# A change to a kernel

A Trainium2 kernel in raw Bass. Each change is traced through the code before it is run; then its result is given, and at the end why.

## The inputs

From the reference program:

~~~python
kernel_name = 'mk_flamingo_gated_d1_seqx_r8_662c69'
~~~

The reference program's inputs, by name, type and shape:

~~~text
x: float32 [16, 128, 256]
ctx_2048: float32 [16, 128, 256]
g_xattn: float32 [1]
g_ffn: float32 [1]
L0_xattn_Wq: float32 [256, 256]
L0_xattn_bq: float32 [256]
L0_xattn_Wkv: float32 [256, 512]
L0_xattn_bkv: float32 [512]
L0_xattn_Wp: float32 [256, 256]
L0_xattn_bp: float32 [256]
L0_ffn_router_w: float32 [32, 256]
L0_ffn_expert_bias: float32 [32]
L0_ffn_gate_w: float32 [32, 128, 256]
L0_ffn_up_w: float32 [32, 128, 256]
L0_ffn_down_w: float32 [32, 256, 128]
L0_ffn_shared_gate_w: float32 [128, 256]
L0_ffn_shared_up_w: float32 [128, 256]
L0_ffn_shared_down_w: float32 [256, 128]
~~~

## The kernel

This version passes the check below. Parts that the changes do not touch are left out, as marked.

~~~python
from contextlib import ExitStack
import numpy as np
import concourse.bass as bass
from concourse import mybir
ALU = mybir.AluOpType
ACT = mybir.ActivationFunctionType
AX = mybir.AxisListType
F32 = mybir.dt.float32
BF16 = mybir.dt.bfloat16
F16 = mybir.dt.float16
U8 = mybir.dt.uint8
U16 = mybir.dt.uint16
I32 = mybir.dt.int32
U32 = mybir.dt.uint32
P = 128
ROUND = 1.5 * 2.0 ** 23
OFFSET = 1024.0
BIG = float(2 ** 17)
SENT = -3.0e38
LN255 = float(np.log(np.float64(255.0)))
class Queue:
    def __init__(self, eng):
        self.eng, self.passed = eng, {}
    def wait_ge(self, sem, value):
        if value > self.passed.get(id(sem), 0):
            self.passed[id(sem)] = value
            self.eng.wait_ge(sem, value)
class Steps:
    def __init__(self, queue, sem):
        self.queue, self.sem, self.n = queue, sem, 0
    def __call__(self, ins):
        ins.then_inc(self.sem, 1)
        self.n += 1
        self.queue.wait_ge(self.sem, self.n)
class Slots:
    def __init__(self):
        self.n = 0
    def upto(self, n):
        while self.n < n:
            self.n += 1
            yield
def build(nc, io):
    T, D = io["x"].shape
    H, HD = 16, D // 16
    E, K = io["router_wT"].shape[1], 4
    I = io["experts"].shape[1] // (E + 1) // (3 * D // P)
    NT, C = T // P, D // P
    PAIRS = H // 2
    REGION = T + P
    NTILE = (T * K - E) // P + E
    FE = 2 * C * I + D
    U = NT * H
    LAST = NT - 1
    with ExitStack() as ctx:
        scopes = [ctx]
        def sb(name, shape, dt=F32):
            return scopes[-1].enter_context(nc.sbuf_tensor(name, shape, dt))
        def sem(name):
            return ctx.enter_context(nc.semaphore(name))
# ... lines 60 to 68 left out
        before = sb("before", [P, P], BF16)
# ... lines 70 to 85 left out
        ident_b = sb("ident_b", [P, P], BF16)
        gates = sb("gates", [P, 2])
        banks = ctx.enter_context(nc.psum_tensor("banks", [P, 8, 512], F32))
        arena = sb("arena", [P, (NT * H * P + PAIRS * T + NT * D) // 2])
        Q_END, K_END = NT * H * P, NT * H * P + PAIRS * T
        arena_b = arena[:].bitcast(BF16)
        qT = arena_b[:, 0:Q_END].rearrange("p (t h q) -> p t h q", t=NT, h=H)
        kT = arena_b[:, Q_END:K_END].rearrange("p (c t) -> p c t", c=PAIRS)
        v_int = arena_b[:, K_END:K_END + NT * D].rearrange("p (n d) -> p n d", n=NT)
        W = arena[:, 0:(E + 1) * FE].rearrange("p (e f) -> p e f", e=E + 1)
        v_corr = sb("v_corr", [P, NT // 2, D], F16)
        minus_offset = sb("minus_offset", [P, P], F16)
        sq = sb("sq", [P, NT, H])
        neg_sq = sb("neg_sq", [P, NT, H])
        scopes.append(ExitStack())
        wq = sb("wq", [P, C, D])
        wkv = sb("wkv", [P, C, 2 * D])
# ... lines 103 to 105 left out
        vTi = qT[:, NT - 2:NT].rearrange("p t h q -> p t (h q)")
# ... lines 107 to 120 left out
        sk = sb("sk", [P, 2, 2, H])
        vmax = sb("vmax", [P, C])
        sv = sb("sv", [P, C])
        rv = sb("rv", [P, C])
        ones_b = sb("ones_b", [P, 2], BF16)
        scopes.pop().close()
        NB, NW, MR = 4, 3, 8
        words = sb("words", [P, NW, T], U16)
        pT = sb("pT", [P, NB, NT, P], F16)
        hmax = sb("hmax", [P, MR, 4])
        umax = sb("umax", [P, MR])
        nb_t = sb("nb_t", [P, MR])
        nbias = sb("nbias", [P, MR])
        psums = sb("psums", [P, NT, H, 2])
        norm = sb("norm", [P, NT, H])
        heads_out = xn
        bytes_of = words[:].bitcast(U8).rearrange("p b (t two) -> p b t two", two=2)
        word_f16 = words[:].bitcast(F16)
        hT_t = sb("hT_t", [P, C, P])
        stat = sb("stat", [P, 6])
        mean_var = sb("mean_var", [P, 2])
        small = sb("small", [P, 8])
        logit = sb("logit", [P, E])
        relu = sb("relu", [P, E])
# ... lines 145 to 149 left out
        mask_b = sb("mask_b", [P, E], BF16)
        R, NY, NX, NXT, NG = 4, 3, 4, 3, 8
        room = words[:].rearrange("p b t -> p (b t)").bitcast(F32)
        gu = room[:, 0:R * 2 * P].rearrange("p (r f) -> p r f", r=R)
        th = room[:, R * 2 * P:R * 3 * P].rearrange("p (r f) -> p r f", r=R)
        hid = room[:, R * 3 * P:R * 4 * P].rearrange("p (r f) -> p r f", r=R)
        y_sb = room[:, R * 4 * P:R * 4 * P + NY * D].rearrange("p (r f) -> p r f", r=NY)
        hidT = arena[:, (E + 1) * FE:(E + 1) * FE + R * P].rearrange("p (r f) -> p r f", r=R)
        room2 = pT[:].rearrange("p b n t -> p (b n t)").bitcast(F32)
        xg = room2[:, 0:NX * D].rearrange("p (r f) -> p r f", r=NX)
        xgT = room2[:, NX * D:(NX + NXT) * D].rearrange("p (r c t) -> p r c t", r=NXT, c=C)
        moved_f = room2[:, (NX + NXT) * D:(NX + NXT) * D + NT * K * E]
        moved = moved_f.rearrange("p (n k e) -> p n k e", n=NT, k=K)
# ... lines 163 to 189 left out
        def bank(k):
            return banks[:, k, :]
# ... lines 192 to 203 left out
        vsum_mm, vsum_read, vsum_done = sem("vsum_mm"), sem("vsum_read"), sem("vsum_done")
        wp_scaled, q_ready, words_filled, ones_b_made = sem("wp_scaled"), sem("q_ready"), sem("words_filled"), sem("ones_b_made")
        q_zero2 = sem("q_zero2")
        max_mm, max_out, max_unit, bias_half, bias_out = sem("max_mm"), sem("max_out"), sem("max_unit"), sem("bias_half"), sem("bias_out")
        exp_mm, exp_out, heads_mm = sem("exp_mm"), sem("exp_out"), sem("heads_mm")
        p_turned = [sem(f"p_turned{n}") for n in range(NB)]
        total_out, inverse_out, scale_out, heads_out_ok = sem("total_out"), sem("inverse_out"), sem("scale_out"), sem("heads_out_ok")
        fillers = sem("fillers")
        heads_turned, hT_out, attn_mm = sem("heads_turned"), sem("hT_out"), sem("attn_mm")
        mean_out, half_bits1, rstd_out, x2_normed = sem("mean_out"), sem("half_bits1"), sem("rstd_out"), sem("x2_normed")
        x2_turned, x2T_out, logit_mm, logit_out = sem("x2_turned"), sem("x2T_out"), sem("logit_mm"), sem("logit_out")
        relu_out, minus_abs, exp_small, plus_two, inverse2 = sem("relu_out"), sem("minus_abs"), sem("exp_small"), sem("plus_two"), sem("inverse2")
        soft_out, half_bits2, choose_out, top_out, top4_out = sem("soft_out"), sem("half_bits2"), sem("choose_out"), sem("top_out"), sem("top4_out")
# ... lines 217 to 229 left out
        yg_in = [sem(f"yg_in{n}") for n in range(NG)]
        row_added, out_st = sem("row_added"), sem("out_st")
        pe, dve, act, pool, sp = (Queue(e) for e in (nc.tensor, nc.vector, nc.scalar, nc.gpsimd, nc.sync))
        vstep, pstep = Steps(dve, dve_step), Steps(pool, pool_step)
        ITEMS = [("k", g) for g in range(NT // 2)] + [("q", g) for g in range(NT // 2)]
        NI = len(ITEMS)
        LAG_X, LAG_V = 3, 6
        EARLY = 6
        TILES = [("shared", t) for t in range(EARLY)] + [("expert", g) for g in range(NTILE)] + \
                [("shared", t) for t in range(EARLY, NT)]
        LAGS = 7
        ADD_BEHIND = 3
        def item_bank(n):
            return (n + 2) % 4
        def item_out_of_act(n, m):
            return 2 * n + m + 1 if n < NI // 2 else NI + 3 * (n - NI // 2) + 2 + m
        def tiles_until(j, kind):
            return sum(k == kind for k, _ in TILES[:max(j, 0)])
        def tensor_turn_x():
            for g in range(NT // 2):
                k = g % 2
                pe.wait_ge(ident_made, 3)
                pe.wait_ge(x_normed, 2 * g + 2)
                pe.wait_ge(xT_out, g - 1)
                for c in range(C):
                    for n in range(2):
                        ins = nc.tensor.transpose(bank(k)[:, (2 * c + n) * P:(2 * c + n + 1) * P],
                                                  xn[:, 2 * g + n, c * P:(c + 1) * P], ident[:])
                ins.then_inc(x_turned, 1)
        def tensor_project(n):
            what, g = ITEMS[n]
            k = item_bank(n)
            row, w, src = (1, wkv, cT) if what == "k" else (0, wq, xT)
            pe.wait_ge(w_in, 64)
            pe.wait_ge(ones_made, 1)
            if what == "k":
                pe.wait_ge(ctx_in, 16)
            else:
                pe.wait_ge(xT_out, g + 1)
            if k < 2 and n < 4:
                pe.wait_ge(xT_out, NT // 2 - 1 + k)
            pe.wait_ge(item_read, n - 3)
            for m in range(2):
                o = bank(k)[:, m * D:(m + 1) * D]
                for c in range(C):
                    nc.tensor.matmul(o, src[:, c, (2 * g + m) * P:(2 * g + m + 1) * P], w[:, c, 0:D], start=(c == 0), stop=False)
                ins = nc.tensor.matmul(o, ones[:], rows[:, row * D:(row + 1) * D], start=False, stop=True)
            ins.then_inc(item_mm, 1)
        def tensor_project_v():
            for c in range(C):
                for t in range(T // 512):
                    n = c * (T // 512) + t
                    k = 6 + t % 2
                    pe.wait_ge(gate_out, 2)
                    pe.wait_ge(v_out, n - 1)
                    for d in range(C):
                        ins = nc.tensor.matmul(bank(k), wkv[:, d, D + c * P:D + (c + 1) * P],
                                               cT[:, d, t * 512:(t + 1) * 512], start=(d == 0), stop=(d == C - 1))
                    ins.then_inc(v_mm, 1)
        def tensor_turn_v(g):
            pe.wait_ge(v_rounded, 1)
            pe.wait_ge(v_int_out, g - 1)
            tb = bank(6 + g % 2).bitcast(BF16)
            for n in range(4):
                for c in range(C):
                    ins = nc.tensor.transpose(tb[:, (2 * n + c) * P:(2 * n + c + 1) * P],
                                              vTi[:, c, (4 * g + n) * P:(4 * g + n + 1) * P], ident_b[:])
            ins.then_inc(v_turned, 1)
        def tensor_sum_v(g):
            k = 6 + g % 2
            pe.wait_ge(ones_b_made, 1)
            pe.wait_ge(v_int_out, NT // 4)
            pe.wait_ge(vsum_read, g - 1)
            for n in range(4):
                ins = nc.tensor.matmul(bank(k)[0:2, (n // 2) * D:(n // 2 + 1) * D], ones_b[:], v_int[:, 4 * g + n, :],
                                       start=(n % 2 == 0), stop=(n % 2 == 1))
            ins.then_inc(vsum_mm, 1)
        def tensor_turn_item(n):
            for m in range(2):
                pe.wait_ge(item_cut, n + 1)
                if n > 0:
                    pe.wait_ge(item_out_act, item_out_of_act(n - 1, m))
                if m == 1:
                    pe.wait_ge(item_out_dve, n - NI // 2)
                tb = bank(4 + m).bitcast(BF16)
                for pair in range(PAIRS):
                    ins = nc.tensor.transpose(tb[:, pair * P:(pair + 1) * P],
                                              q4[:, n % 2, m, 2 * pair:2 * pair + 2, :, :].rearrange("p h s d -> p (h s d)"),
                                              ident_b[:])
                ins.then_inc(item_turned, 1)
        def tensor_setup():
# ... lines 321 to 323 left out
            nc.tensor.matmul(bank(6)[:, 0:2], ones[:], rows[:, 3 * D:3 * D + 2], start=True, stop=True)
            nc.tensor.matmul(bank(6)[:, 2:2 + E], ones[:], eb[:], start=True, stop=True).then_inc(gate_mm, 1)
            for n in range(2):
                tensor_project(n)
            tensor_turn_x()
            tensor_project_v()
            for n in range(NI):
                if n + 2 < NI:
                    tensor_project(n + 2)
                if 2 <= n < 2 + NT // 4:
                    tensor_turn_v(n - 2)
                if 2 + NT // 4 <= n < 2 + NT // 2:
                    tensor_sum_v(n - 2 - NT // 4)
                if n > 0:
                    tensor_turn_item(n - 1)
            tensor_turn_item(NI - 1)
        def score(out, u, k0):
            t, h = divmod(u, H)
            return nc.tensor.matmul(out, qT[:, t, h, :], kT[:, h // 2, k0:k0 + 512], start=True, stop=True)
        def tensor_scores_max(u, m):
            j = 4 * u + m
            pe.wait_ge(max_out, j - 1)
            score(bank(j % 2), u, m * 512).then_inc(max_mm, 1)
        def tensor_scores_exp(u, half):
            j = 2 * u + half
            pe.wait_ge(exp_out, j - 1)
            for m in range(2):
                ins = score(bank(3 + 2 * (j % 2) + m), u, (2 * half + m) * 512)
            ins.then_inc(exp_mm, 1)
        def tensor_heads(u, half):
            t, h = divmod(u, H)
            cols = slice(h * HD, (h + 1) * HD)
            pe.wait_ge(p_turned[u % NB], 16 * (u // NB + 1))
            pe.wait_ge(heads_out_ok, t)
            for kt in range(half * NT // 2, (half + 1) * NT // 2):
                ins = nc.tensor.matmul(bank(7)[:, cols], pT[:, u % NB, kt, :], v_int[:, kt, cols],
                                       start=(kt == 0), stop=(kt == NT - 1))
                if kt % 2 == 0:
                    nc.tensor.matmul(bank(7)[:, cols], minus_offset[:], v_corr[:, kt // 2, cols], start=False, stop=False)
            if half == 1:
                ins.then_inc(heads_mm, 1)
        def tensor_after(t):
            s, ts = Slots(), slice(t * P, (t + 1) * P)
            yield from s.upto(2)
            pe.wait_ge(heads_out_ok, t + 1)
            pe.wait_ge(logit_out, t)
            for c in range(C):
                ins = nc.tensor.transpose(half_a[:, c * P:(c + 1) * P], heads_out[:, t, c * P:(c + 1) * P], ident[:])
            ins.then_inc(heads_turned, 1)
            yield from s.upto(6)
            pe.wait_ge(hT_out, t + 1)
            pe.wait_ge(wp_scaled, 1)
            nc.tensor.matmul(half_a, hT_t[:, 0, :], wp[:, 0, :], start=True, stop=False)
            yield from s.upto(7)
            nc.tensor.matmul(half_a, hT_t[:, 1, :], wp[:, 1, :], start=False, stop=False)
            yield from s.upto(8)
            nc.tensor.matmul(half_a, ones[:], rows[:, 2 * D:3 * D], start=False, stop=True).then_inc(attn_mm, 1)
            yield from s.upto(28)
            pe.wait_ge(x2_normed, t + 1)
            for c in range(C):
                ins = nc.tensor.transpose(half_a[:, c * P:(c + 1) * P], xn[:, t, c * P:(c + 1) * P], ident[:])
            ins.then_inc(x2_turned, 1)
            yield from s.upto(32)
            pe.wait_ge(x2T_out, t + 1)
            for c in range(C):
                ins = nc.tensor.matmul(half_a[:, 0:E], x2T[:, c, ts], wr[:, c, :], start=(c == 0), stop=(c == C - 1))
            ins.then_inc(logit_mm, 1)
            yield from s.upto(72)
            if t < LAST:
                pe.wait_ge(mask_out, t + 1)
            else:
                pe.wait_ge(mask_out, LAST)
                pe.wait_ge(mask_last, 1)
            pe.wait_ge(keys_raw, t)
            nc.tensor.matmul(half_b[:, 0:E], before[:], mask_b[:], start=True, stop=False)
            nc.tensor.matmul(half_b[:, 0:E], ones_sq[:], load[:], start=False, stop=True).then_inc(rank_mm, 1)
        def tensor_attention():
            pe.wait_ge(item_out_act, item_out_of_act(NI - 1, 1))
            pe.wait_ge(item_out_dve, NI // 2)
            pe.wait_ge(vsum_done, NT // 4)
            pe.wait_ge(iota_made, 8)
            after = []
            def slot():
                for a in after[::-1]:
                    next(a, None)
            for i in range(U + LAG_V):
                a, v = i - LAG_X, i - LAG_V
                for half in range(2):
                    if i < U:
                        tensor_scores_max(i, 2 * half)
                    if 0 <= a < U:
                        tensor_scores_exp(a, half)
                    slot()
                    if i < U:
                        tensor_scores_max(i, 2 * half + 1)
                    if v >= 0:
                        tensor_heads(v, half)
                    if half == 0:
                        slot()
                if v >= 0 and v % H == H - 1:
                    after = after[-1:] + [tensor_after(v // H)]
                slot()
            return slot
        def tensor_experts(slot):
            pe.wait_ge(max_out, 4 * U)
            pe.wait_ge(exp_out, 2 * U)
            for n in range(NB):
                pe.wait_ge(p_turned[n], 16 * (U // NB))
            pe.wait_ge(heads_out_ok, NT)
            expert_of = {}
            def turn_rows(j):
                kind, g = TILES[j]
                if kind != "expert":
                    return
                pe.wait_ge(xg_in[g % NX], 16 * (g // NX + 1))
                pe.wait_ge(t_copy, g - 1)
                for c in range(C):
                    ins = nc.tensor.transpose(bank(j % 2)[:, c * P:(c + 1) * P], xg[:, g % NX, c * P:(c + 1) * P], ident[:])
                ins.then_inc(t_turn, 1)
            def turn_hidden(j):
                pe.wait_ge(t_hid, j + 1)
                pe.wait_ge(t_hcopy, j - 1)
                nc.tensor.transpose(bank(4 + j % 2)[:, 0:P], hid[:, j % R, :], ident[:]).then_inc(t_hturn, 1)
            def gate_up(j):
                kind, t = TILES[j]
# ... lines 449 to 459 left out
            def name_expert(j):
                kind, g = TILES[j]
                if kind == "shared":
                    pe.wait_ge(expert_in[0], 16)
                    expert_of[j] = 0
                else:
                    pe.wait_ge(expert_in[0], 16 * ((E + 2) // 2))
                    pe.wait_ge(expert_in[1], 16 * ((E + 1) // 2))
                    pe.wait_ge(expert_out, 1)
                    expert_of[j] = nc.tensor.value_load(expert_i[0:1, g:g + 1], min_val=1, max_val=E)
            def down(j):
                kind, g = TILES[j]
                pe.wait_ge(t_hcopy, j + 1)
                pe.wait_ge(t_out, tiles_until(j - 1, "expert"))
                pe.wait_ge(t_shared, tiles_until(j - 1, "shared"))
                w = W[:, bass.ds(expert_of.pop(j), 1), 2 * C * I:FE].rearrange("p o f -> p (o f)")
                nc.tensor.matmul(bank(6 + j % 2)[:, 0:D], hidT[:, j % R, :], w, start=True, stop=True).then_inc(t_down, 1)
            def tiles(start, stop, beside):
                for i in range(start, stop + LAGS - 1):
                    for lag, part in ((0, turn_rows), (5, turn_hidden), (2, gate_up), (1, name_expert), (6, down)):
                        if start <= i - lag < stop:
                            part(i - lag)
                    beside()
            def slots():
                for _ in range(12):
                    slot()
# ... lines 486 to 514 left out
        def vector_quantise(n):
            what, g = ITEMS[n]
            b = n % 2
            x = quant[b]
            ps = bank(item_bank(n)).rearrange("p (n h d) -> p n h d", n=2, h=H)
            s = sk[:, b] if what == "k" else sq[:, 2 * g:2 * g + 2, :]
            scale = 1.0 if what == "k" else 0.25
            dve.wait_ge(item_mm, n + 1)
            dve.wait_ge(item_cut, n - 1)
            vstep(nc.vector.tensor_reduce(amax[:], ps, AX.X, ALU.max, apply_absolute_value=True))
            vstep(nc.vector.tensor_scalar(s, amax[:], scale / 127.0, 1e-8, ALU.mult, ALU.max))
            vstep(nc.vector.reciprocal(rec[:], s))
            if scale != 1.0:
                vstep(nc.vector.tensor_scalar(rec[:], rec[:], scale, None, ALU.mult))
            nc.vector.tensor_tensor(x, ps, rec[:].unsqueeze(3).broadcast_to([P, 2, H, HD]), ALU.mult).then_inc(item_read, 1)
            dve.wait_ge(item_read, n + 1)
            vstep(nc.vector.tensor_scalar(x, x, 127.0, -127.0, ALU.min, ALU.max))
            if what == "q":
                dve.wait_ge(item_turned, 2 * (n - 1))
                x = q4[:, b, :, :, 0, :]
            nc.vector.tensor_scalar(x, quant[b], ROUND, ROUND, ALU.add, ALU.subtract).then_inc(item_whole, 1)
        def vector_quantise_v():
            dve.wait_ge(v_out, C * T // 512)
            vstep(nc.vector.tensor_reduce(vmax[:], vT, AX.X, ALU.max, apply_absolute_value=True))
            vstep(nc.vector.tensor_scalar(sv[:], vmax[:], 1.0 / 127.0, 1e-8, ALU.mult, ALU.max))
            vstep(nc.vector.reciprocal(rv[:], sv[:]))
            for c in range(C):
                ins = nc.vector.tensor_scalar(vT[:, c, :], vT[:, c, :], rv[:, c:c + 1], 127.0, ALU.mult, ALU.min)
            vstep(ins)
            vstep(nc.vector.tensor_scalar(vT, vT, -127.0, ROUND, ALU.max, ALU.add))
            dve.wait_ge(zero_made, 1)
            nc.vector.tensor_scalar(vTi, vT, ROUND, None, ALU.subtract).then_inc(v_rounded, 1)
            dve.wait_ge(late_in, 48)
            for c in range(C):
                ins = nc.vector.tensor_scalar(wp[:, c, :], wp[:, c, :], sv[:, c:c + 1], None, ALU.mult)
            ins.then_inc(wp_scaled, 1)
        def vector_sum_v(g):
            sums = bank(6 + g % 2)[0:2, :]
            dve.wait_ge(ident_made, 3)
            dve.wait_ge(zero_made, 2)
            dve.wait_ge(slots_zero, 16)
            dve.wait_ge(vsum_mm, g + 1)
            vstep(nc.vector.tensor_copy(vs_hi, sums))
            nc.vector.tensor_tensor(vs_lo, sums, vs_hi, ALU.subtract).then_inc(vsum_read, 1)
            dve.wait_ge(vsum_read, g + 1)
            vstep(nc.vector.tensor_scalar(vs_lo, vs_lo, ident[0:2, 1:2], None, ALU.mult))
            nc.vector.scalar_tensor_tensor(out=v_corr[0:2, 2 * g:2 * g + 2, :].rearrange("p n d -> p (n d)"),
                                           in0=vs_hi, scalar=ident[0:2, 0:1], in1=vs_lo,
                                           op0=ALU.mult, op1=ALU.add).then_inc(vsum_done, 1)
            dve.wait_ge(vsum_done, g + 1)
        def vector_turn_item(n):
            what, g = ITEMS[n]
            if what == "q":
                dve.wait_ge(item_turned, 2 * n + 2)
                dve.wait_ge(q_zero2, 1)
                nc.vector.tensor_copy(qT[64:P, 2 * g + 1, 1:H:2, :],
                                      bank(5).bitcast(BF16).rearrange("p (c t) -> p c t", c=PAIRS)[64:P]).then_inc(item_out_dve, 1)
        def vector_setup():
            vstep(nc.vector.memset(q4[:], 0.0))
            nc.vector.memset(ones_b[:], 1.0).then_inc(ones_b_made, 1)
            vector_layer_norm()
            for n in range(NI):
                vector_quantise(n)
                if n == 1:
                    vector_quantise_v()
                if 2 + NT // 4 <= n < 2 + NT // 2:
                    vector_sum_v(n - 2 - NT // 4)
                if n > 0:
                    vector_turn_item(n - 1)
            vector_turn_item(NI - 1)
            dve.wait_ge(item_whole, NI)
            nc.vector.tensor_scalar(neg_sq[:], sq[:], -1.0, None, ALU.mult).then_inc(q_ready, 1)
        def vector_max(u, m):
            j = 4 * u + m
            dve.wait_ge(max_mm, j + 1)
            dve.wait_ge(bias_out, u // 2 - MR // 2 + 1)
            nc.vector.tensor_reduce(hmax[:, u % MR, m:m + 1], bank(j % 2), AX.X, ALU.max).then_inc(max_out, 1)
        def vector_max_units(u):
            two = slice(u % MR, u % MR + 2)
            dve.wait_ge(max_out, 4 * u + 8)
            nc.vector.tensor_reduce(umax[:, two], hmax[:, two, :], AX.X, ALU.max).then_inc(max_unit, 1)
        def vector_inverse(t):
            n = norm[:, t, :]
            dve.wait_ge(total_out, t + 1)
            nc.vector.reciprocal(n, n).then_inc(inverse_out, 1)
        def vector_norm(t):
            dve.wait_ge(scale_out, t + 1)
            dve.wait_ge(heads_mm, t * H + H)
            nc.vector.tensor_tensor(heads_out[:, t, :].rearrange("p (h d) -> p h d", h=H),
                                    bank(7)[:, 0:D].rearrange("p (h d) -> p h d", h=H),
                                    norm[:, t, :].unsqueeze(2).broadcast_to([P, H, HD]), ALU.mult).then_inc(heads_out_ok, 1)
        def newton(alu, step, x, y, t1):
            step(alu.tensor_tensor(t1, y, y, ALU.mult))
            step(alu.tensor_tensor(t1, t1, x, ALU.mult))
            yield
            step(alu.tensor_scalar(t1, t1, -0.5, 1.5, ALU.mult, ALU.add))
            step(alu.tensor_tensor(y, y, t1, ALU.mult))
            yield
        def first_root(alu, step, y):
            step(alu.tensor_scalar(y.bitcast(I32), y.bitcast(I32), -1.0, float(0x5f3759df), ALU.mult, ALU.add))
# ... lines 615 to 740 left out
            def slot():
                for a in after[::-1]:
                    next(a, None)
# ... lines 744 to 827 left out
            yield
            nc.vector.tensor_reduce(share[:], moved, AX.X, ALU.add).then_inc(share_out, 1)
            dve.wait_ge(share_out, 1)
        def vector_experts(slot):
            dve.wait_ge(exp_out, 2 * U)
            for n in range(NB):
                dve.wait_ge(p_turned[n], 16 * (U // NB))
            dve.wait_ge(heads_mm, U)
            vstep(nc.vector.tensor_scalar(half_gate[:], gates[:, 1:2], 0.5, None, ALU.mult))
            def hidden_copy(j):
                dve.wait_ge(t_hturn, j + 1)
                dve.wait_ge(t_down, j - R + 1)
                nc.vector.tensor_copy(hidT[:, j % R, :], bank(4 + j % 2)[:, 0:P]).then_inc(t_hcopy, 1)
            def clip(j):
                b = (0 if j < EARLY else 2) + j % 2
                dve.wait_ge(t_gu, j + 1)
                dve.wait_ge(t_tanh, j - R + 1)
                dve.wait_ge(t_hid, j - R + 1)
                nc.vector.tensor_scalar(gu[:, j % R, :], bank(b)[:, 0:2 * I], 7.0, -7.0, ALU.min, ALU.max).then_inc(t_clip, 1)
            def hidden(j):
                q = j % R
                dve.wait_ge(t_tanh, j + 1)
                dve.wait_ge(t_hturn, j - R + 1)
                nc.vector.scalar_tensor_tensor(out=hid[:, q, :], in0=th[:, q, :], scalar=1.0, in1=gu[:, q, 0:I],
                                               op0=ALU.add, op1=ALU.mult).then_inc(t_gate, 1)
                dve.wait_ge(t_gate, j + 1)
                nc.vector.tensor_tensor(hid[:, q, :], hid[:, q, :], gu[:, q, I:2 * I], ALU.mult).then_inc(t_hid, 1)
            def shared_add(j):
                kind, t = TILES[j]
                if kind == "shared":
                    dve.wait_ge(t_down, j + 1)
                    nc.vector.scalar_tensor_tensor(out=x_sb[:, t, :], in0=bank(6 + j % 2)[:, 0:D], scalar=half_gate[:],
                                                   in1=x_sb[:, t, :], op0=ALU.mult, op1=ALU.add).then_inc(t_shared, 1)
            def add_row(m):
                t, k = divmod(m, K)
                dve.wait_ge(yg_in[m % NG], 16 * (m // NG + 1))
                dve.wait_ge(row_added, m)
                dve.wait_ge(t_shared, t + 1)
                nc.vector.scalar_tensor_tensor(out=x_sb[:, t, :], in0=yg[:, m % NG, :], scalar=share[:, t, k:k + 1],
                                               in1=x_sb[:, t, :], op0=ALU.mult, op1=ALU.add).then_inc(row_added, 1)
            def tiles(start, stop, beside):
                for i in range(start, stop + LAGS - 1):
                    for lag, part in ((5, hidden_copy), (2, clip), (3, hidden), (6, shared_add)):
                        if start <= i - lag < stop:
                            part(i - lag)
                    beside(i)
            def slots(i):
                for _ in range(12):
                    slot()
            tiles(0, EARLY, slots)
            vector_find_tiles()
            places, added = vector_places(), [0]
            stored_from = EARLY + NTILE - 1 + LAGS - 1
            def beside(i):
                next(places, None)
                if i >= stored_from:
                    added[0] += 2
                    for m in range(max(added[0] - 2 - ADD_BEHIND, 0), max(added[0] - ADD_BEHIND, 0)):
                        add_row(m)
            tiles(EARLY, len(TILES), beside)
            for m in range(max(added[0] - ADD_BEHIND, 0), NT * K):
                add_row(m)
        def scalar_loads():
            nc.scalar.dma_start(cT[:], io["ctxT"].rearrange("(c p) t -> p c t", p=P)).then_inc(ctx_in, 16)
            nc.scalar.dma_start(wp[:], io["wp"].rearrange("(c p) d -> p c d", p=P)).then_inc(late_in, 16)
            nc.scalar.dma_start(wr[:], io["router_wT"].rearrange("(c p) e -> p c e", p=P)).then_inc(late_in, 16)
            nc.scalar.dma_start(eb[:], io["expert_bias"]).then_inc(late_in, 16)
        def scalar_fill(n):
            what, g = ITEMS[n]
            b = n % 2
            if what == "k":
                hi, mid = q4[:, b, :, :, 0, :], q4[:, b, :, :, 1, :]
                act.wait_ge(k_full, n + 1)
                act.wait_ge(item_turned, 2 * (n - 1))
                nc.scalar.copy(hi, kfull[b]).then_inc(k_hi, 1)
                act.wait_ge(k_rest, n + 1)
                nc.scalar.copy(mid, quant[b]).then_inc(k_mid, 1)
# ... lines 905 to 918 left out
        def scalar_setup():
# ... lines 920 to 929 left out
            for c in range(C):
                for t in range(T // 512):
                    act.wait_ge(v_mm, c * (T // 512) + t + 1)
                    act.wait_ge(x_turned, NT // 2)
                    nc.scalar.activation(vT[:, c, t * 512:(t + 1) * 512], bank(6 + t % 2), ACT.Identity,
                                         bias=bv[:, c:c + 1]).then_inc(v_out, 1)
            for n in range(NI):
                if 2 <= n < 2 + NT // 4:
                    g = n - 2
                    act.wait_ge(v_turned, g + 1)
                    nc.scalar.copy(v_int[:, 4 * g:4 * g + 4, :],
                                   bank(6 + g % 2).bitcast(BF16).rearrange("p (n d) -> p n d", n=4)).then_inc(v_int_out, 1)
# ... lines 942 to 945 left out
        def scalar_exp(u, half):
            t, h = divmod(u, H)
            j = 2 * u + half
            b0 = 3 + 2 * (j % 2)
            act.wait_ge(exp_mm, j + 1)
            act.wait_ge(bias_out, u // 2 + 1)
            if u >= NW:
                act.wait_ge(p_turned[(u - NW) % NB], 16 * ((u - NW) // NB + 1))
            nc.scalar.activation(bytes_of[:, u % NW, half * (T // 2):(half + 1) * (T // 2), 0:1],
                                 banks[:, b0:b0 + 2, :].rearrange("p m (n o) -> p (m n) o", o=1), ACT.Exp,
                                 bias=nbias[:, u % MR:u % MR + 1], scale=sq[:, t, h:h + 1],
                                 accum_out=psums[:, t, h, half:half + 1]).then_inc(exp_out, 1)
        def scalar_after(t):
            s, ts = Slots(), slice(t * P, (t + 1) * P)
            yield from s.upto(3)
            act.wait_ge(heads_turned, t + 1)
            nc.scalar.copy(hT_t[:].rearrange("p c t -> p (c t)"), half_a).then_inc(hT_out, 1)
            yield from s.upto(29)
            act.wait_ge(x2_turned, t + 1)
            nc.scalar.copy(x2T[:, :, ts], half_a.rearrange("p (c t) -> p c t", c=C)).then_inc(x2T_out, 1)
            yield from s.upto(36)
            act.wait_ge(minus_abs, t + 1)
            nc.scalar.activation(w2[:], w1[:], ACT.Exp).then_inc(exp_small, 1)
        def scalar_attention():
            after = []
            def slot():
                for a in after[::-1]:
                    next(a, None)
            act.wait_ge(words_filled, 1)
            for i in range(U + LAG_V):
                a, v = i - LAG_X, i - LAG_V
# ... lines 977 to 982 left out
                if v >= 0 and v % H == H - 1:
                    after = after[-1:] + [scalar_after(v // H)]
                slot()
            return slot
        def scalar_experts(slot):
            for n in range(NB):
                act.wait_ge(p_turned[n], 16 * (U // NB))
            act.wait_ge(heads_mm, U)
            def copy_rows(j):
                kind, g = TILES[j]
                if kind == "expert":
                    act.wait_ge(t_turn, g + 1)
                    act.wait_ge(t_gu, EARLY + g - NXT + 1)
                    nc.scalar.copy(xgT[:, g % NXT].rearrange("p c t -> p (c t)"), bank(j % 2)[:, 0:D]).then_inc(t_copy, 1)
            def gate(j):
                act.wait_ge(t_clip, j + 1)
                act.wait_ge(t_gate, j - R + 1)
                nc.scalar.activation(th[:, j % R, :], gu[:, j % R, 0:I], ACT.Tanh, scale=0.5).then_inc(t_tanh, 1)
            def out(j):
                kind, g = TILES[j]
                if kind == "expert":
                    act.wait_ge(t_down, j + 1)
                    act.wait_ge(y_st[g % NY], 16 * (g // NY))
                    nc.scalar.copy(y_sb[:, g % NY, :], bank(6 + j % 2)[:, 0:D]).then_inc(t_out, 1)
            def tiles(start, stop, slots):
                for i in range(start, stop + LAGS - 1):
                    for lag, part in ((0, copy_rows), (2, gate), (6, out)):
                        if start <= i - lag < stop:
                            part(i - lag)
                    for _ in range(slots):
                        slot()
            tiles(0, EARLY, 12)
            tiles(EARLY, len(TILES), 0)
# ... lines 1016 to 1040 left out
        def gpsimd_fill(n):
            what, g = ITEMS[n]
            b = n % 2
            x = quant[b]
            hi, mid, lo = (q4[:, b, :, :, j, :] for j in range(3))
            pool.wait_ge(item_whole, n + 1)
            if what == "q":
                nc.gpsimd.tensor_copy(mid, hi)
                nc.gpsimd.tensor_copy(lo, hi).then_inc(item_cut, 1)
                return
            nc.gpsimd.tensor_tensor(kfull[b], x, sk[:, b].unsqueeze(3).broadcast_to([P, 2, H, HD]), ALU.mult).then_inc(k_full, 1)
            pool.wait_ge(k_hi, n + 1)
            nc.gpsimd.tensor_tensor(x, kfull[b], hi, ALU.subtract).then_inc(k_rest, 1)
            pool.wait_ge(k_mid, n + 1)
            nc.gpsimd.tensor_tensor(lo, x, mid, ALU.subtract).then_inc(item_cut, 1)
        def gpsimd_setup():
            gpsimd_constants()
            for n in range(NI):
                if n == 1 + NT // 4:
                    pool.wait_ge(v_turned, NT // 4)
                    nc.gpsimd.memset(vTi, 0.0).then_inc(q_zero2, 1)
                gpsimd_fill(n)
            pool.wait_ge(item_turned, 2 * NI)
            pool.wait_ge(item_mm, NI)
            nc.gpsimd.memset(words[:], 0x6400).then_inc(words_filled, 1)
            nc.gpsimd.memset(choose[:], SENT).then_inc(fillers, 1)
            nc.gpsimd.memset(top4[:], SENT).then_inc(fillers, 1)
        def gpsimd_bias(u):
            t, h = divmod(u, H)
            two = slice(u % MR, u % MR + 2)
            pool.wait_ge(max_unit, u // 2 + 1)
            pool.wait_ge(exp_out, 2 * (u + 1 - MR) + 2)
            pool.wait_ge(q_ready, 1)
            nc.gpsimd.tensor_tensor(nb_t[:, two], umax[:, two], neg_sq[:, t, h:h + 2], ALU.mult).then_inc(bias_half, 1)
            pool.wait_ge(bias_half, u // 2 + 1)
            nc.gpsimd.tensor_scalar(nbias[:, two], nb_t[:, two], LN255, None, ALU.add).then_inc(bias_out, 1)
        def gpsimd_total(t):
            pool.wait_ge(exp_out, 2 * (t * H + H))
            nc.gpsimd.tensor_tensor(norm[:, t, :], psums[:, t, :, 0], psums[:, t, :, 1], ALU.add).then_inc(total_out, 1)
            pool.wait_ge(inverse_out, t + 1)
            nc.gpsimd.tensor_scalar(norm[:, t, :], norm[:, t, :], 1e-8, None, ALU.max).then_inc(scale_out, 1)
        def gpsimd_after(t):
            s = Slots()
# ... lines 1084 to 1151 left out
        def gpsimd_attention():
            after = []
            def slot():
                for a in after[::-1]:
                    next(a, None)
            for i in range(U + LAG_V):
                v = i - LAG_V
                slot()
                if v >= 0 and v % H == H - 1:
                    gpsimd_total(v // H)
                slot()
                slot()
                if i < U and i % 2 == 1:
                    gpsimd_bias(i - 1)
                if v >= 0 and v % H == H - 1:
                    after = after[-1:] + [gpsimd_after(v // H)]
                slot()
            return slot
        def gpsimd_experts(slot):
            for _ in range(12 * (EARLY + LAGS - 1)):
                slot()
            def fetch(g):
                pool.wait_ge(t_turn, g - NX + 1)
                pool.wait_ge(x_norm_st, 16 * NT)
                pool.wait_ge(rows_out, 1)
                nc.gpsimd.indirect_dma_start(
                    out=xg[:, g % NX, :], out_offset=None, in_=io["x_norm"],
                    in_offset=bass.IndirectOffsetOnAxis(ap=rows_i[:, g:g + 1].bitcast(U32), axis=0)).then_inc(xg_in[g % NX], 16)
# ... lines 1180 to 1195 left out
        def sync_setup():
            nc.sync.dma_start(x_sb[:], io["x"].rearrange("(n p) d -> p n d", p=P)).then_inc(x_in, 16)
            nc.sync.dma_start(wq[:], io["wq"].rearrange("(c p) d -> p c d", p=P)).then_inc(w_in, 16)
            nc.sync.dma_start(wkv[:], io["wkv"].rearrange("(c p) d -> p c d", p=P)).then_inc(w_in, 16)
            nc.sync.dma_start(rows[:], io["rows"]).then_inc(w_in, 16)
            nc.sync.dma_start(bv[:], io["bv"]).then_inc(w_in, 16)
            sp.wait_ge(zero_made, 2)
            nc.sync.dma_start(io["slots"].rearrange("(p n) o -> p (n o)", p=P), spare[:, 0:E * REGION // P]).then_inc(slots_zero, 16)
        def sync_weights(n):
            nc.sync.dma_start(W[:, n, :], io["experts"][:, n * FE:(n + 1) * FE]).then_inc(expert_in[n % 2], 16)
        def sync_attention():
            asked = 0
            stored = 0
            for i in range(U + LAG_V):
                a, v = i - LAG_X, i - LAG_V
                if 0 <= a < U:
                    sp.wait_ge(exp_out, 2 * a + 2)
                    if a >= NB:
                        sp.wait_ge(heads_mm, a - NB + 1)
                    nc.sync.dma_start_transpose(pT[:, a % NB, :, :], word_f16[:, a % NW, :]).then_inc(p_turned[a % NB], 16)
                    over = a // H
                    if over > 0 and a % 4 in (1, 3) and a % H > LAG_X and asked <= E and (asked + 1) * FE * 4 <= over * H * P * 2:
                        sp.wait_ge(exp_mm, 2 * over * H)
                        sp.wait_ge(max_mm, 4 * over * H)
                        sync_weights(asked)
                        asked += 1
# ... lines 1222 to 1225 left out
        def sync_x_norm(t):
            sp.wait_ge(x2_normed, t + 1)
            nc.sync.dma_start(io["x_norm"][t * P:(t + 1) * P, :], xn[:, t, :]).then_inc(x_norm_st, 16)
        def sync_experts(asked, stored):
            sp.wait_ge(max_mm, 4 * U)
            sp.wait_ge(exp_mm, 2 * U)
            sp.wait_ge(heads_mm, U)
            for n in range(asked, E + 1):
                sync_weights(n)
# ... lines 1235 to 1243 left out
        def tensor_program():
            tensor_setup()
            tensor_experts(tensor_attention())
        def vector_program():
            vector_setup()
            vector_experts(vector_attention())
        def scalar_program():
            scalar_setup()
            scalar_experts(scalar_attention())
        def gpsimd_program():
            gpsimd_setup()
            gpsimd_experts(gpsimd_attention())
        def sync_program():
            sync_setup()
            sync_experts(*sync_attention())
# ... lines 1259 to 1263 left out
def kernel(x, ctx_2048, g_xattn, g_ffn, L0_xattn_Wq, L0_xattn_bq, L0_xattn_Wkv, L0_xattn_bkv, L0_xattn_Wp,
# ... lines 1265 to 1269 left out
    D = x.shape[-1]
# ... lines 1271 to 1291 left out
    io = {k: nc.dram_tensor(f"in_{k}", a.shape, mybir.dt.from_np(a.dtype), kind="ExternalInput").ap()
          for k, a in arrays.items()}
    T = arrays["x"].shape[0]
    io["out"] = nc.dram_tensor("out_y", (T, D), F32, kind="ExternalOutput").ap()
    E, K = arrays["router_wT"].shape[1], 4
    io["slots"] = nc.dram_tensor("slots", (E * (T + 128), 1), F32, kind="Internal").ap()
    io["x_norm"] = nc.dram_tensor("x_norm", (T, D), F32, kind="Internal").ap()
    io["y_rows"] = nc.dram_tensor("y_rows", (((T * K - E) // 128 + E) * 128, D), F32, kind="Internal").ap()
# ... lines 1300 to 1303 left out
~~~

## The check

Each version is built for the chip and then run in the instruction-level simulator with its race detector on. The run must end, and the outputs must be finite and agree with the reference within bounds. A version can fail by a data race, a semaphore race, a deadlock, NaN or inf, wrong values, a read of memory that it has not written, or a refusal by the build. The simulator fills memory that was never written with NaN and refuses most reads of bytes that still belong to an earlier tile. The race detector takes semaphore waits and drains, with what follows from them, as order. Queue order serves between TensorE's matmuls and transposes, except in the row-tile case below; on another engine it does not order a compute instruction's write after an earlier compute instruction's read, whatever the distance. It also counts as data races, when nothing orders them, two engines on one PSUM bank and 32-partition quadrant, reads included; two matmuls from different row tiles of one tiling mode into one bank and quadrant; and two Pool instructions in which different Q7 cores both read or both write the same 16 partitions, the cores being counted from each operand's start partition. A wait on an engine's compute instruction covers its earlier compute instructions. Most reads of SBUF or PSUM bytes last written under another tensor's name are refused, padding included.

## Change 1, to the kernel above

~~~diff
--- before.py
+++ after.py
@@ -93,7 +93,7 @@
         kT = arena_b[:, Q_END:K_END].rearrange("p (c t) -> p c t", c=PAIRS)
         v_int = arena_b[:, K_END:K_END + NT * D].rearrange("p (n d) -> p n d", n=NT)
         W = arena[:, 0:(E + 1) * FE].rearrange("p (e f) -> p e f", e=E + 1)
-        v_corr = sb("v_corr", [P, NT // 2, D], F16)
+        v_corr = sb("v_corr", [P, NT // 4 + 1, D], F16)
         minus_offset = sb("minus_offset", [P, P], F16)
         sq = sb("sq", [P, NT, H])
         neg_sq = sb("neg_sq", [P, NT, H])
@@ -124,9 +124,12 @@
         rv = sb("rv", [P, C])
         ones_b = sb("ones_b", [P, 2], BF16)
         scopes.pop().close()
-        NB, NW, MR = 4, 3, 8
-        words = sb("words", [P, NW, T], U16)
-        pT = sb("pT", [P, NB, NT, P], F16)
+        NB, NW, NU, MR = 5, 3, 3, 8
+        WIDE, PACKED = NT // 2, NT // 4
+        CHUNKS = WIDE + PACKED
+        words = sb("words", [P, NW, CHUNKS * P], U16)
+        pT = sb("pT", [P, NB, CHUNKS, P], F16)
+        pU = sb("pU", [P, NU, PACKED, 2, P], BF16)
         hmax = sb("hmax", [P, MR, 4])
         umax = sb("umax", [P, MR])
         nb_t = sb("nb_t", [P, MR])
@@ -134,7 +137,9 @@
         psums = sb("psums", [P, NT, H, 2])
         norm = sb("norm", [P, NT, H])
         heads_out = xn
-        bytes_of = words[:].bitcast(U8).rearrange("p b (t two) -> p b t two", two=2)
+        wide_bytes = words[:, :, 0:WIDE * P].bitcast(U8).rearrange("p b (t two) -> p b t two", two=2)
+        packed_bytes = words[:, :, WIDE * P:CHUNKS * P].bitcast(U8)
+        turned_bytes = pT[:, :, WIDE:CHUNKS, :].bitcast(U8).rearrange("p b c (q two) -> p b c two q", two=2)
         word_f16 = words[:].bitcast(F16)
         hT_t = sb("hT_t", [P, C, P])
         stat = sb("stat", [P, 6])
@@ -153,7 +158,8 @@
         gu = room[:, 0:R * 2 * P].rearrange("p (r f) -> p r f", r=R)
         th = room[:, R * 2 * P:R * 3 * P].rearrange("p (r f) -> p r f", r=R)
         hid = room[:, R * 3 * P:R * 4 * P].rearrange("p (r f) -> p r f", r=R)
-        y_sb = room[:, R * 4 * P:R * 4 * P + NY * D].rearrange("p (r f) -> p r f", r=NY)
+        room3 = pU[:].rearrange("p b c two t -> p (b c two t)").bitcast(F32)
+        y_sb = room3[:, 0:NY * D].rearrange("p (r f) -> p r f", r=NY)
         hidT = arena[:, (E + 1) * FE:(E + 1) * FE + R * P].rearrange("p (r f) -> p r f", r=R)
         room2 = pT[:].rearrange("p b n t -> p (b n t)").bitcast(F32)
         xg = room2[:, 0:NX * D].rearrange("p (r f) -> p r f", r=NX)
@@ -207,6 +213,7 @@
         max_mm, max_out, max_unit, bias_half, bias_out = sem("max_mm"), sem("max_out"), sem("max_unit"), sem("bias_half"), sem("bias_out")
         exp_mm, exp_out, heads_mm = sem("exp_mm"), sem("exp_out"), sem("heads_mm")
         p_turned = [sem(f"p_turned{n}") for n in range(NB)]
+        p_unpacked = sem("p_unpacked")
         total_out, inverse_out, scale_out, heads_out_ok = sem("total_out"), sem("inverse_out"), sem("scale_out"), sem("heads_out_ok")
         fillers = sem("fillers")
         heads_turned, hT_out, attn_mm = sem("heads_turned"), sem("hT_out"), sem("attn_mm")
@@ -233,12 +240,18 @@
         vstep, pstep = Steps(dve, dve_step), Steps(pool, pool_step)
         ITEMS = [("k", g) for g in range(NT // 2)] + [("q", g) for g in range(NT // 2)]
         NI = len(ITEMS)
-        LAG_X, LAG_V = 3, 6
+        LAG_X, LAG_U, LAG_V = 3, 6, 7
         EARLY = 6
         TILES = [("shared", t) for t in range(EARLY)] + [("expert", g) for g in range(NTILE)] + \
                 [("shared", t) for t in range(EARLY, NT)]
         LAGS = 7
         ADD_BEHIND = 3
+        def keys_of(kt):
+            if kt < NT // 2:
+                return slice(kt * P, (kt + 1) * P)
+            c, two = divmod(kt - NT // 2, 2)
+            start = T // 2 + 2 * c * P + two
+            return slice(start, start + 2 * P - 1, 2)
         def item_bank(n):
             return (n + 2) % 4
         def item_out_of_act(n, m):
@@ -293,7 +306,7 @@
             for n in range(4):
                 for c in range(C):
                     ins = nc.tensor.transpose(tb[:, (2 * n + c) * P:(2 * n + c + 1) * P],
-                                              vTi[:, c, (4 * g + n) * P:(4 * g + n + 1) * P], ident_b[:])
+                                              vTi[:, c, keys_of(4 * g + n)], ident_b[:])
             ins.then_inc(v_turned, 1)
         def tensor_sum_v(g):
             k = 6 + g % 2
@@ -332,7 +345,7 @@
                     tensor_project(n + 2)
                 if 2 <= n < 2 + NT // 4:
                     tensor_turn_v(n - 2)
-                if 2 + NT // 4 <= n < 2 + NT // 2:
+                if 2 + NT // 4 <= n < 2 + 3 * NT // 8:
                     tensor_sum_v(n - 2 - NT // 4)
                 if n > 0:
                     tensor_turn_item(n - 1)
@@ -350,18 +363,24 @@
             for m in range(2):
                 ins = score(bank(3 + 2 * (j % 2) + m), u, (2 * half + m) * 512)
             ins.then_inc(exp_mm, 1)
-        def tensor_heads(u, half):
+        def tensor_heads_wide(u):
             t, h = divmod(u, H)
             cols = slice(h * HD, (h + 1) * HD)
             pe.wait_ge(p_turned[u % NB], 16 * (u // NB + 1))
             pe.wait_ge(heads_out_ok, t)
-            for kt in range(half * NT // 2, (half + 1) * NT // 2):
-                ins = nc.tensor.matmul(bank(7)[:, cols], pT[:, u % NB, kt, :], v_int[:, kt, cols],
-                                       start=(kt == 0), stop=(kt == NT - 1))
+            for kt in range(WIDE):
+                nc.tensor.matmul(bank(7)[:, cols], pT[:, u % NB, kt, :], v_int[:, kt, cols], start=(kt == 0), stop=False)
                 if kt % 2 == 0:
                     nc.tensor.matmul(bank(7)[:, cols], minus_offset[:], v_corr[:, kt // 2, cols], start=False, stop=False)
-            if half == 1:
-                ins.then_inc(heads_mm, 1)
+        def tensor_heads_packed(u):
+            h = u % H
+            cols = slice(h * HD, (h + 1) * HD)
+            pe.wait_ge(p_unpacked, 2 * u + 2)
+            for c in range(PACKED):
+                for two in range(2):
+                    ins = nc.tensor.matmul(bank(7)[:, cols], pU[:, u % NU, c, two, :], v_int[:, WIDE + 2 * c + two, cols],
+                                           start=False, stop=(c == PACKED - 1 and two == 1))
+            ins.then_inc(heads_mm, 1)
         def tensor_after(t):
             s, ts = Slots(), slice(t * P, (t + 1) * P)
             yield from s.upto(2)
@@ -400,7 +419,7 @@
         def tensor_attention():
             pe.wait_ge(item_out_act, item_out_of_act(NI - 1, 1))
             pe.wait_ge(item_out_dve, NI // 2)
-            pe.wait_ge(vsum_done, NT // 4)
+            pe.wait_ge(vsum_done, NT // 8)
             pe.wait_ge(iota_made, 8)
             after = []
             def slot():
@@ -416,8 +435,10 @@
                     slot()
                     if i < U:
                         tensor_scores_max(i, 2 * half + 1)
-                    if v >= 0:
-                        tensor_heads(v, half)
+                    if v >= 0 and half == 0:
+                        tensor_heads_wide(v)
+                    if v >= 0 and half == 1:
+                        tensor_heads_packed(v)
                     if half == 0:
                         slot()
                 if v >= 0 and v % H == H - 1:
@@ -428,7 +449,7 @@
             pe.wait_ge(max_out, 4 * U)
             pe.wait_ge(exp_out, 2 * U)
             for n in range(NB):
-                pe.wait_ge(p_turned[n], 16 * (U // NB))
+                pe.wait_ge(p_turned[n], 16 * len(range(n, U, NB)))
             pe.wait_ge(heads_out_ok, NT)
             expert_of = {}
             def turn_rows(j):
@@ -577,7 +598,7 @@
                 vector_quantise(n)
                 if n == 1:
                     vector_quantise_v()
-                if 2 + NT // 4 <= n < 2 + NT // 2:
+                if 2 + NT // 4 <= n < 2 + 3 * NT // 8:
                     vector_sum_v(n - 2 - NT // 4)
                 if n > 0:
                     vector_turn_item(n - 1)
@@ -831,7 +852,7 @@
         def vector_experts(slot):
             dve.wait_ge(exp_out, 2 * U)
             for n in range(NB):
-                dve.wait_ge(p_turned[n], 16 * (U // NB))
+                dve.wait_ge(p_turned[n], 16 * len(range(n, U, NB)))
             dve.wait_ge(heads_mm, U)
             vstep(nc.vector.tensor_scalar(half_gate[:], gates[:, 1:2], 0.5, None, ALU.mult))
             def hidden_copy(j):
@@ -951,7 +972,8 @@
             act.wait_ge(bias_out, u // 2 + 1)
             if u >= NW:
                 act.wait_ge(p_turned[(u - NW) % NB], 16 * ((u - NW) // NB + 1))
-            nc.scalar.activation(bytes_of[:, u % NW, half * (T // 2):(half + 1) * (T // 2), 0:1],
+            out = wide_bytes[:, u % NW, :, 0:1] if half == 0 else packed_bytes[:, u % NW, :].unsqueeze(2)
+            nc.scalar.activation(out,
                                  banks[:, b0:b0 + 2, :].rearrange("p m (n o) -> p (m n) o", o=1), ACT.Exp,
                                  bias=nbias[:, u % MR:u % MR + 1], scale=sq[:, t, h:h + 1],
                                  accum_out=psums[:, t, h, half:half + 1]).then_inc(exp_out, 1)
@@ -986,7 +1008,7 @@
             return slot
         def scalar_experts(slot):
             for n in range(NB):
-                act.wait_ge(p_turned[n], 16 * (U // NB))
+                act.wait_ge(p_turned[n], 16 * len(range(n, U, NB)))
             act.wait_ge(heads_mm, U)
             def copy_rows(j):
                 kind, g = TILES[j]
@@ -1062,7 +1084,7 @@
                 gpsimd_fill(n)
             pool.wait_ge(item_turned, 2 * NI)
             pool.wait_ge(item_mm, NI)
-            nc.gpsimd.memset(words[:], 0x6400).then_inc(words_filled, 1)
+            nc.gpsimd.memset(words[:, :, 0:WIDE * P], 0x6400).then_inc(words_filled, 1)
             nc.gpsimd.memset(choose[:], SENT).then_inc(fillers, 1)
             nc.gpsimd.memset(top4[:], SENT).then_inc(fillers, 1)
         def gpsimd_bias(u):
@@ -1074,6 +1096,11 @@
             nc.gpsimd.tensor_tensor(nb_t[:, two], umax[:, two], neg_sq[:, t, h:h + 2], ALU.mult).then_inc(bias_half, 1)
             pool.wait_ge(bias_half, u // 2 + 1)
             nc.gpsimd.tensor_scalar(nbias[:, two], nb_t[:, two], LN255, None, ALU.add).then_inc(bias_out, 1)
+        def gpsimd_unpack(u, part):
+            mine = slice(part * PACKED // 2, (part + 1) * PACKED // 2)
+            pool.wait_ge(p_turned[u % NB], 16 * (u // NB + 1))
+            pool.wait_ge(heads_mm, u - NU + 1)
+            nc.gpsimd.tensor_copy(pU[:, u % NU, mine, :, :], turned_bytes[:, u % NB, mine, :, :]).then_inc(p_unpacked, 1)
         def gpsimd_total(t):
             pool.wait_ge(exp_out, 2 * (t * H + H))
             nc.gpsimd.tensor_tensor(norm[:, t, :], psums[:, t, :, 0], psums[:, t, :, 1], ALU.add).then_inc(total_out, 1)
@@ -1159,10 +1186,14 @@
                 slot()
                 if v >= 0 and v % H == H - 1:
                     gpsimd_total(v // H)
+                if 0 <= i - LAG_U < U:
+                    gpsimd_unpack(i - LAG_U, 0)
                 slot()
                 slot()
                 if i < U and i % 2 == 1:
                     gpsimd_bias(i - 1)
+                if 0 <= i - LAG_U < U:
+                    gpsimd_unpack(i - LAG_U, 1)
                 if v >= 0 and v % H == H - 1:
                     after = after[-1:] + [gpsimd_after(v // H)]
                 slot()
~~~

### Trace

1. Hunks in order.
- `v_corr`: 8 rows of D become 5.
- `NB` 4→5, `NU=3`, `WIDE=8`, `PACKED=4`, `CHUNKS=12`; `words`, `pT` resized; `pU` (BF16) added.
- `bytes_of` becomes `wide_bytes`, `packed_bytes`, `turned_bytes`.
- `y_sb` moves from `words` to `pU` (`room3`).
- Semaphore `p_unpacked`; `LAG_U=6`, `LAG_V` 6→7; `keys_of`.
- `tensor_turn_v` uses `keys_of`; `tensor_sum_v` and `vector_sum_v` run for two groups; `vsum_done` wait 4→2.
- `tensor_heads` splits into wide and packed, bank 7.
- End waits on `p_turned[n]` become `16 * len(range(n, U, NB))`.
- `scalar_exp` output by half; the `words` memset covers the wide part.
- `gpsimd_unpack` added, called twice per trip.

2. Sizes. `T // 512` loops, `ctx_2048` and two 512-column scores per half give T=2048, NT=16. C=2 and H=16 give D=256, HD=16, U=256. `gu` slots of 2P columns take `bank(b)[:, 0:2 * I]`, so I=128, FE=768. `W` plus `hidT` must fit the arena of 26624 fp32: (E+1)·768+512 allows E up to 33.

3. Does `v_corr` still hold what is read? Heads read `v_corr[:, kt // 2]` for kt=0..7: rows 0..3. `vector_sum_v` at g=0,1 writes `2 * g:2 * g + 2`: rows 0..3. Row 4 is unused there. The wait on `slots_zero` before writing `v_corr` suggests that `spare` views it; E·17 fp32 at E=32 is 544, against 512 for four rows and 640 for five. The definition of `spare` is left out, but the extra row has this plausible use.

4. Aliases. `words` per partition: 3·1536·2 = 9216 B = 2304 fp32; gu, th and hid end at 2048. `pU`: 3·4·2·128·2 = 6144 B = 1536 fp32; `y_sb` needs 768. `pT`: 5·12·128·2 = 15360 B = 3840 fp32; `room2` needs 7·256 + 64·E, 3840 at E=32. That is an exact fit. Other views in lines 163 to 189 are left out. Net growth is 6144−3072−1024−1536 = 512 B.

5. Does the byte order agree? `packed_bytes` holds keys 1024..2047 consecutively, so word j holds keys 1024+2j and 1024+2j+1. The transpose puts word c·128+p at partition p, chunk 8+c. `turned_bytes[..., two, q]` at partition p is therefore key 1024+256c+2p+two. `keys_of(8+2c+two)` starts at 1024+256c+two with step 2: the same key. For kt=15 the start is 1793 and the stop 2048, giving 128 elements inside the range. `v_int[:, WIDE + 2 * c + two]` carries that index. The orders agree for c=0, two=0 and c=3, two=1.

6. Values. Wide words are 0x6400 plus a byte, 1024+p in fp16, corrected by `minus_offset` and `v_corr` for kt 0..7. Packed bytes become BF16 integers 0..255, which BF16 holds exactly, with no offset. Both halves meet in one group: `start=(kt == 0)`, then only `start=False`, stop at the last packed matmul. Another head starts only after that, so `first_mm` clearing bank 7's bits disturbs no open group. This matches the bit rule in the Trainium skill's PSUM page.

7. Activation shapes. Wide: `wide_bytes[:, u % NW, :, 0:1]` is [P,1024,1]; packed: [P,1024] with `unsqueeze(2)`; input two banks as [P,1024,1]. All 1024 packed bytes are written before the DMA reads them, so the narrower memset leaves no unwritten byte: `sp.wait_ge(exp_out, 2 * a + 2)`. The high bytes of the wide words come from the memset, which ACT awaits through `words_filled`.

8. Slot `pT`. Transpose a overwrites the slot of a−5 after `heads_mm >= a-4`. Its readers are PE wide and now Pool. Pool's read of unit a−5 ends before `p_unpacked` reaches 2(a−5)+2, which PE awaits before the matmul that increments `heads_mm`. a=5 waits 1; a=255 waits 251. The Pool read is covered transitively.

9. Slot `pU`. `pool.wait_ge(heads_mm, u - NU + 1)`: u=3 waits 1, u=100 waits 98, u=255 waits 253, each naming the head that last read the slot. Part 0 writes chunks 0..1, part 1 chunks 2..3; the bytes are disjoint. PE's `2 * u + 2` reaches 512 at the end. Only Pool increments it. All operands are SBUF, legal on Pool, and every core handles its own partitions.

10. `words` slots and `p_turned`. Exp u waits for the transpose of u−3 on `p_turned[(u-NW) % NB]`, count (u−3)//5+1. Transposes a and a+5 share a semaphore, but a+5 is issued only after `heads_mm >= a+1`, hence after a landed, so no two DMAs fill one count. Finals: n=0 has 52 DMAs (832), the rest 51 (816), matching `len(range(n, U, NB))`.

11. Can Pool's new waits close a cycle? Pool trip i unpacks u=i−6: it needs exp from ACT trip i−3, its transpose, and heads u−3, PE trip i−2. PE trip i takes packed(i−7), unpacked in Pool trip i−1. Pool trip i−1 may run `gpsimd_bias(i-2)`, needing maxima of units i−2 and i−1, scored by PE trip i−1. Each edge points backwards. First: Pool trip 6 unpacks 0, PE trip 7 uses it. Last: Pool trip 261 unpacks 255, PE trip 262 uses it; the loops run to 262. At tile ends, `gpsimd_total` sits before unpack of the next unit and needs exps and DVE's reciprocal only. The vector loop's placement and parts of the sync loop are left out.

12. Expert phase reuse. ACT writes `y_sb` after `heads_mm >= U`, so every `pU` read is past, and Pool's writes before it. DVE waits the same before working in the old `words` and `pT`. `gpsimd_after` and `gpsimd_experts` are partly left out.

13. Overlays of the closed scope. `pU` is first written after `p_turned[0]`, hence after exp 0, `bias_out` and `max_out`, whose PE scores waited for `item_out_act`, `item_out_dve` and `vsum_done`. Two sums are made and two awaited. Setup readers are finished.

14. Is the packed data harmful as fp16? The transpose moves `word_f16`; a word with high byte 0xFF and a nonzero low byte is an fp16 NaN pattern, and the row maximum gives bytes near 255. No arithmetic consumes it: Pool reads through `bitcast(U8)`, PE reads only chunks 0..7 of `pT`. A DMA copy moves bytes. The Trainium skill does not say whether bit patterns count as NaN in a checker; this stays a residual risk of E.

15. Weighing. No printed line gives a race, a missing count or an index fault. The riskiest new access is the Pool read of `turned_bytes` against the next transpose, closed by `sp.wait_ge(heads_mm, a - NB + 1)` behind `pe.wait_ge(p_unpacked, 2 * u + 2)`. The remaining doubts are NaN patterns in the fp16 transpose and hidden aliases. The forecast is a pass.

Verdict before the run: it passes the check (chance of passing: 69 in 100).

### Result

The version produced NaN or inf.

~~~text
NonfiniteError: words has 51 nan elements, 0.02593994140625%
~~~

## Trying a fix

Step 14 found this as a residual risk. The percentage gives 51 of 196608 = 128·1536 elements: one slot that `dma_start_transpose` reads through `word_f16`. Wide words stay finite, so packed pairs alone form NaNs; high bytes 0x7C–0x7F and 0xFC–0xFF can, not only 0xFF.

~~~diff
--- before.py
+++ after.py
@@ -1244,5 +1244,5 @@
                     if a >= NB:
                         sp.wait_ge(heads_mm, a - NB + 1)
-                    nc.sync.dma_start_transpose(pT[:, a % NB, :, :], word_f16[:, a % NW, :]).then_inc(p_turned[a % NB], 16)
+                    nc.sync.dma_start_transpose(pT[:, a % NB, :, :].bitcast(U16), words[:, a % NW, :]).then_inc(p_turned[a % NB], 16)
                     over = a // H
                     if over > 0 and a % 4 in (1, 3) and a % H > LAG_X and asked <= E and (asked + 1) * FE * 4 <= over * H * P * 2:
~~~

Both sides of the transpose become U16, the true type of two packed bytes, so no pattern is a NaN in the source or in `pT`. Bytes, counts, slots and space stay the same; PE still reads only the wide chunks as F16, all finite. The new risk is a build refusal: the Trainium skill's DMA page names bf16 and fp16 for the transpose. A later fault in unpacking or the expert phase may also still be hidden. Chance of passing: 70 in 100.

The patched version passed the check.

The run confirms that typing both sides of the transpose U16 ends the message, and that no second fault showed behind it; the patched version was not run on a chip. The patch only quiets the check: the program moves the same bytes to the same places. It adds no order and gives up no part of the change. No other printed place needs the same mend.

## Why change 1 failed

The simulator refuses a float-typed DMA source that holds NaN, even where no arithmetic follows; the message and the repair, which changes only dtypes, bear this out. Before the change the constant high byte 0x64 kept every word finite. The DMA page describes the transpose as reordering data, and both sides were F16, so no cast applied. That page lists only bf16 and fp16; the simulator's acceptance of U16 settles nothing about a chip.

On a chip. Only the checker objects to this; by the code and the pages no harm to the result on a chip follows (not run).

The trace in hindsight. Step 14 reached the right place but left it as "a residual risk of E". "No arithmetic consumes it" and "A DMA copy moves bytes" are sound about the data, but the check lists "NaN or inf" as a failure, and the transpose's source operand was typed F16.

Its pattern was also too narrow: "high byte 0xFF and a nonzero low byte" omits 0xFF over zero and the lower high bytes that the try names. The printed code showed the exposure: `LN255` in `gpsimd_bias`, two U8 results per word, and `word_f16` unchanged by the diff.

The recounts in steps 4, 8, 9 and 10 (512 B of net growth, waits of 251 and 253, finals 832 and 816) hold. Step 15 gave the doubt too little weight, since bytes near 255 make such patterns likely: its forecast of a pass was wrong, and the access that failed was the transpose's read of `word_f16`, not the Pool read that it called the riskiest.

To carry over. When a change packs raw bytes into words that a DMA still reads through a float view, list which byte pairs form NaN or inf in that dtype and treat the typed operand itself as checked by the simulator, even where no arithmetic follows.
